# A change to a kernel

A Trainium2 kernel in raw Bass. Each change is traced through the code before it is run; then its result is given, and at the end why.

## The kernel

This version passes the check below. Parts that the changes do not touch are left out, as marked.

~~~python
import concourse.bass as bass
from concourse import mybir
from contextlib import ExitStack
F32 = mybir.dt.float32
I32 = mybir.dt.int32
ALU = mybir.AluOpType
ACT = mybir.ActivationFunctionType
AX = mybir.AxisListType
def later(n, least):
    return not isinstance(n, int) or n >= least
def gnn_program(nc, x, src, dst, edge_type, W1, b1, W2, b2, eps, Wrel, rel_bias, Wloop, out):
    N, D = x.shape
    E, = src.shape
    R = Wrel.shape[0]
    P = 128
    C = D // P
    KT = 8
    GE = KT * P
    NG = -(-E // GE)
    TAIL = E - (NG - 1) * GE
    TAIL_P = TAIL // KT
    NB = 2
    GB = NG // NB
    SLOTS = 4
# ... lines 25 to 38 stand in the diff
    NCH = R * D // 512
    RC = 512 // D
    assert NG == NB * GB and NG == SLOTS * ROUNDS and TAIL % KT == 0 and (NT - 1) % (2 * ST) == 0
    assert NOWHERE > N + W and NCH == 4 and C == 2
    h0_rows = nc.dram_tensor("h0_rows", (N, D), F32, kind="Internal").ap()
    msg_rows = nc.dram_tensor("msg_rows", (N, R * D), F32, kind="Internal").ap()
    msg_table = msg_rows.rearrange("n (r d) -> (n r) d", r=R)
    rest_rows = nc.dram_tensor("rest_rows", (N, D), F32, kind="Internal").ap()
    with ExitStack() as ctx:
        def sb(name, shape, dt=F32):
            return ctx.enter_context(nc.sbuf_tensor(name, shape, dt))
        def sem(name):
            return ctx.enter_context(nc.semaphore(name))
        sums = sb("sums", [P, C, ACC])
        rows = sb("rows", [P, SLOTS, KT, D])
# ... lines 54 to 59 stand in the diff
        base_i = sb("base_i", [P, NG], I32)
        check = sb("check", [P, 4])
        in_windows = sb("in_windows", [P, 1], I32)
        iota_i = sb("iota_i", [P, W], I32)
        iota_w = sb("iota_w", [P, W])
        window = sb("window", [P, W])
        part_i = sb("part_i", [P, 1], I32)
        part_f = sb("part_f", [P, 1])
        ident = sb("ident", [P, P])
        first = sb("first", [P, P])
        w1 = sb("w1", [P, C, D])
        w2 = sb("w2", [P, C, D])
        wrel = sb("wrel", [P, C, R, D])
        wloop = sb("wloop", [P, C, D])
        b1_c = sb("b1_c", [P, C])
        b2_r = sb("b2_r", [P, D])
        bias_r = sb("bias_r", [P, D])
        eps1 = sb("eps1", [P, 1])
        lneps = sb("lneps", [P, 1])
        xin = sb("xin", [P, 2, ST, D])
        h_out = sb("h_out", [P, 2, ST, D])
        stats = sb("stats", [P, 2, ST, 6])
        meanvar = sb("meanvar", [P, 2, ST, 2])
# ... lines 83 to 98 stand in the diff
        s_lists = sem("s_lists")
        s_float = sem("s_float")
        s_const = sem("s_const")
        s_iota = sem("s_iota")
        s_ident = sem("s_ident")
        s_weights = sem("s_weights")
        s_eps_in = sem("s_eps_in")
        s_eps = sem("s_eps")
        s_listT = sem("s_listT")
        s_listC = sem("s_listC")
# ... lines 109 to 111 left out
        s_viol = sem("s_viol")
        s_max = sem("s_max")
        s_maxT = sem("s_maxT")
        s_flag = sem("s_flag")
        s_xin = [sem(f"s_xin{n}") for n in range(2)]
# ... lines 117 to 122 left out
        s_h0t = sem("s_h0t")
        s_self = sem("s_self")
        s_h0st = [sem(f"s_h0st{n}") for n in range(2)]
        s_free = [sem(f"s_free{n}") for n in range(SLOTS)]
        s_idx = [sem(f"s_idx{n}") for n in range(SLOTS)]
        s_rows = [sem(f"s_rows{n}") for n in range(SLOTS)]
        s_onehot = sem("s_onehot")
        s_group = sem("s_group")
# ... lines 131 to 140 stand in the diff
        s_x1b = sem("s_x1b")
        s_stats3 = sem("s_stats3")
        s_mv3 = sem("s_mv3")
        s_std3 = sem("s_std3")
        s_rstd3 = sem("s_rstd3")
        s_shift3 = sem("s_shift3")
        s_h1 = sem("s_h1")
        s_h1tp = sem("s_h1tp")
        s_h1t = sem("s_h1t")
        s_msg = [sem(f"s_msg{n}") for n in range(NCH)]
# ... lines 151 to 163 stand in the diff
        def set_of(rows_ap, n):
            return rows_ap[bass.ds(n * ST * P, ST * P), :].rearrange(set_rows, p=P)
        @block.sync
        def _(sp):
            for n in range(2):
                sp.dma_start(xin[:, n], set_of(x, n)).then_inc(s_xin[n], 16)
            for to, of in ((eps1[:], eps.partition_broadcast(P)), (b2_r[:], b2.partition_broadcast(P)),
                           (bias_r[:], rel_bias.partition_broadcast(P)),
                           (w1[:], W1.rearrange("(k p) d -> p k d", p=P)),
# ... lines 173 to 176 left out
                sp.dma_start(to, of).then_inc(s_weights, 16)
            sp.dma_start(b1_c[:], b1.rearrange("(o p) -> p o", p=P), allow_slow_non_contiguous=True
                         ).then_inc(s_weights, 16)
            sp.wait_ge(s_pad, 1)
            for raw, flat in ((src_raw, src), (type_raw, edge_type), (dst_raw, dst)):
                g = 0
                for b, m in ((0, GB), (1, GB - 2), (1, 1)):
                    p0 = g - GB * b
                    sp.dma_start(raw[p0:p0 + m, b, :],
                                 flat[g * GE:(g + m) * GE].rearrange("(g e) -> g e", e=GE)).then_inc(s_lists, 16)
                    g += m
                sp.dma_start(raw[GB - 1:GB, 1, 0:TAIL],
                             flat[(NG - 1) * GE:E].rearrange("(g e) -> g e", g=1)).then_inc(s_lists, 16)
            def h0_set(i, n, s, tiles, then):
                sp.wait_ge(s_h0, n + 1)
# ... lines 192 to 255 stand in the diff
            nc.gpsimd.iota(part_i[:], pattern=[[0, 1]], base=0, channel_multiplier=1).then_inc(s_const, 1)
            nc.gpsimd.memset(src_raw, 0)
            nc.gpsimd.memset(type_raw, 0)
            nc.gpsimd.memset(dst_raw, NOWHERE).then_inc(s_pad, 1)
# ... lines 260 to 264 left out
            nc.gpsimd.tensor_scalar(to_msg_f, src_f, float(R), None, ALU.mult).then_inc(s_float, 1)
            pool.wait_ge(s_float, 3)
            nc.gpsimd.tensor_tensor(to_msg_f, to_msg_f, type_f, ALU.add).then_inc(s_float, 1)
            pool.wait_ge(s_float, 4)
            nc.gpsimd.tensor_copy(dst_f, dst_raw).then_inc(s_float, 1)
# ... lines 270 to 289 stand in the diff
            def h0_set(i, n, s, tiles):
                act.wait_ge(s_mv, n + 1)
                nc.scalar.activation(std[:, s, 0:tiles], meanvar[:, s, 0:tiles, 1], ACT.Sqrt,
                                     bias=lneps[:]).then_inc(s_std, 1)
                act.wait_ge(s_shift, n + 1)
                if later(n, 2):
                    act.wait_ge(s_h0t, n - 1)
                    act.wait_ge(s_h0st[s], 16 * i)
                for t in range(tiles):
                    last = nc.scalar.activation(h_out[:, s, t], xin[:, s, t], ACT.Relu,
                                                bias=shift[:, s, t:t + 1], scale=rstd[:, s, t:t + 1])
                last.then_inc(s_h0, 1)
# ... lines 302 to 304 left out
            with act.Fori(1, PAIRS) as i:
                for s in range(2):
                    h0_set(i, 2 * i + s, s, ST)
            h0_set(PAIRS, SETS, 0, 1)
            for n in range(3 * NB * 2):
                a, b, h = n // (NB * 2), n // 2 % NB, n % 2
                act.wait_ge(s_listT, n + 1)
                to = idx_all[:, a] if a < 2 else dst_all[:]
# ... lines 313 to 388 stand in the diff
                dve.wait_ge(s_xin[s], 16 * (i + 1))
                for t in range(tiles):
                    last = nc.vector.bn_stats(stats[:, s, t], xin[:, s, t])
                last.then_inc(s_stats, 1)
                dve.wait_ge(s_stats, n + 1)
                dve.sem_inc(s_pass["dve"], 1)
                for t in range(tiles):
                    last = nc.vector.bn_aggr(meanvar[:, s, t], stats[:, s, t])
                last.then_inc(s_mv, 1)
            def stage_norm(n, s, tiles):
                dve.wait_ge(s_std, n + 1)
                nc.vector.reciprocal(rstd[:, s, 0:tiles], std[:, s, 0:tiles]).then_inc(s_rstd, 1)
                dve.wait_ge(s_rstd, n + 1)
                nc.vector.scalar_tensor_tensor(out=shift[:, s, 0:tiles], in0=meanvar[:, s, 0:tiles, 0],
                                               scalar=-1.0, in1=rstd[:, s, 0:tiles],
                                               op0=ALU.mult, op1=ALU.mult).then_inc(s_shift, 1)
            def stage_self(n, s, tiles):
                at = n * (ST * P) if tiles == ST else LAST
                dve.wait_ge(s_h0t, n + 1)
                for c in range(C):
                    last = nc.vector.tensor_scalar(sums[:, c, bass.ds(at, tiles * P)],
                                                   bank[2 * s + c][:, 0:tiles * P], eps1[:], None, ALU.mult)
# ... lines 411 to 416 stand in the diff
            nc.vector.tensor_copy(iota_w[:], iota_i[:])
            nc.vector.tensor_copy(part_f[:], part_i[:]).then_inc(s_iota, 1)
            dve.wait_ge(s_iota, 2)
            nc.vector.memset(first[0:1, :], 1.0)
            nc.vector.tensor_scalar(ident[:], iota_w[:], part_f[:], None, ALU.is_equal).then_inc(s_ident, 1)
            dve.wait_ge(s_weights, 16 * NCONST)
# ... lines 423 to 440 left out
            nc.vector.tensor_copy(base_i[:], bank[0][:, 0:NG]).then_inc(s_base_c, 1)
            dve.wait_ge(s_base_c, 1)
            nc.vector.tensor_tensor(local[:, 0:NG], dst_all[:], base_f[:].unsqueeze(2).broadcast_to([P, NG, KT]),
                                    ALU.subtract).then_inc(s_local, 1)
            dve.wait_ge(s_local, 1)
            mid = onehot[:, 0:2].rearrange("p q k w -> p (q k w)")[:, 0:NG * KT].rearrange("p (g k) -> p g k", k=KT)
            nc.vector.tensor_scalar(mid, local[:, 0:NG], -(W - 1) / 2, None, ALU.add).then_inc(s_viol, 1)
            dve.wait_ge(s_viol, 1)
            nc.vector.tensor_reduce(check[:, 0:1], mid[:, 0:NG - 1], axis=AX.XY, op=ALU.max,
                                    apply_absolute_value=True)
            nc.vector.tensor_reduce(check[0:TAIL_P, 2:3], mid[0:TAIL_P, NG - 1], axis=AX.X, op=ALU.max,
# ... lines 452 to 463 stand in the diff
                    onehot[:, q], nodes.unsqueeze(1).broadcast_to([P, KT, W]),
                    dests.rearrange("p g k -> p (g k)").unsqueeze(2).broadcast_to([P, KT, W]), ALU.is_equal)
# ... lines 466 to 472 stand in the diff
                    with dve.Fori(0, ROUNDS) as i:
# ... lines 474 to 484 stand in the diff
                    with dve.Fori(0, ROUNDS) as i:
                        for b in range(SLOTS):
                            g = SLOTS * i + b
                            nc.vector.tensor_scalar(window[:], iota_w[:], -float(W), None, ALU.add
                                                    ).then_inc(s_window, 1)
                            with dve.Fori(0, NT) as w:
                                n = g * NT + w
                                dve.wait_ge(s_window, n + g + (layer * NG * (NT + 1) + 1))
                                nc.vector.tensor_scalar(window[:], window[:], float(W), None, ALU.add
                                                        ).then_inc(s_window, 1)
                                dve.wait_ge(s_window, n + g + (layer * NG * (NT + 1) + 2))
                                one_hots(0, window[:], dst_all[:, bass.ds(g, 1), :]).then_inc(s_onehot, 1)
                                dve.wait_ge(s_group, n + (done + 1))
                                dve.wait_ge(s_added, n + (done + FREE_BANKS))
                                add(0, w * W).then_inc(s_added, 1)
# ... lines 500 to 577 stand in the diff
                pe.sem_inc(s_free[b], 1)
            pe.wait_ge(s_ident, 1)
            def turn_h0(n, s, tiles):
                pe.wait_ge(s_h0, n + 1)
                if later(n, 2):
                    pe.wait_ge(s_self, n - 1)
                for t in range(tiles):
                    for c in range(C):
                        last = nc.tensor.transpose(bank[2 * s + c][:, t * P:(t + 1) * P],
                                                   h_out[:, s, t, c * P:(c + 1) * P], ident[:])
                last.then_inc(s_h0t, 1)
# ... lines 589 to 595 left out
            for flat, ready in ((src_f, 1), (to_msg_f, 4), (dst_f, 5)):
                pe.wait_ge(s_float, ready)
                for b in range(NB):
                    for h in range(2):
                        if n >= 4:
                            pe.wait_ge(s_listC, n - 3)
                        for k in range(4):
                            last = nc.tensor.transpose(bank[4 + n % 4][:, k * GB:(k + 1) * GB],
                                                       flat[0:GB, b, 4 * h + k:GE:KT], ident[0:GB, 0:GB])
                        last.then_inc(s_listT, 1)
                        n += 1
            pe.wait_ge(s_listC, n)
            pe.wait_ge(s_self, SETS + 1)
            nc.tensor.matmul(bank[0][:, 0:NG], first[:], dst_all[:, :, 0], start=True, stop=True
                             ).then_inc(s_base, 1)
# ... lines 611 to 617 stand in the diff
                    for c in range(C):
# ... lines 619 to 634 stand in the diff
                        for b in range(SLOTS):
                            g = SLOTS * i + b
                            with pe.Fori(0, NT) as w:
                                pe.wait_ge(s_rows[b], 16 * KT * i + 16 * KT * (layer * ROUNDS + 1))
# ... lines 639 to 720 stand in the diff
    import numpy as _np
    import concourse.bacc as _bacc
    from concourse import mybir as _mybir
# ... lines 724 to 734 left out
~~~

## The check

Each version is built for the chip and then run in the instruction-level simulator with its race detector on. The run must end, and the outputs must be finite and agree with the reference within bounds. A version can fail by a data race, a semaphore race, a deadlock, NaN or inf, wrong values, a read of memory that it has not written, or a refusal by the build. The simulator fills memory that was never written with NaN and refuses most reads of bytes that still belong to an earlier tile.

## Change 1, to the kernel above

~~~diff
--- before.py
+++ after.py
@@ -25,14 +25,18 @@
     ROUNDS = NG // SLOTS
     W = P
     NT = -(-N // P)
-    LAST = N - P
-    OVER = (NT - 1) * P - LAST
+    LAST = (NT - 1) * P
+    LEFT = N - LAST
+    SPLIT = LEFT // 16 * 16
+    EARLY = NT - 3
     ACC = N + W
     ST = 4
     SETS = (NT - 1) // ST
     PAIRS = SETS // 2
     FREE_BANKS = 2
     NCONST = 9
+    PLAN = 6
+    MSG_BANK = (5, 6, 7, 5)
     NOWHERE = 1 << 14
     HALF = 0.5 ** 0.5
     LN_EPS = 1e-5
@@ -54,6 +58,14 @@
         onehot = sb("onehot", [P, 2, KT, W])
         idx_all = sb("idx_all", [P, 2, NG, KT], I32)
         idx = sb("idx", [P, SLOTS, KT], I32)
+        ready = sb("ready", [1, NG])
+        ready_i = sb("ready_i", [1, NG], I32)
+        done_f = sb("done_f", [1, NG + 1])
+        tile_i = sb("tile_i", [1, NG + 1], I32)
+        turn_i = sb("turn_i", [1, NG], I32)
+        ones = sb("ones", [1, NG])
+        steps_back = sb("steps_back", [P, NG])
+        zeros = sb("zeros", [P, C, P])
         dst_all = sb("dst_all", [P, NG, KT])
         local = sb("local", [P, NG + 1, KT])
         base_f = sb("base_f", [P, NG])
@@ -83,16 +95,22 @@
         std = sb("std", [P, 2, ST])
         rstd = sb("rstd", [P, 2, ST])
         shift = sb("shift", [P, 2, ST])
-        hidden = sb("hidden", [P, 2, C, P])
-        x1 = sb("x1", [P, 2, D])
-        h1t = sb("h1t", [P, 2, C, P])
-        msg = sb("msg", [P, 2, R * D])
+        hidden = sb("hidden", [P, C, P])
+        x1 = sb("x1", [P, D])
+        h1t = sb("h1t", [P, C, P])
+        msg = sb("msg", [P, R * D])
+        turned = sb("turned", [P, C, P])
+        x_in = sb("x_in", [P, D])
+        x_b2 = sb("x_b2", [P, D])
+        x1_bias = sb("x1_bias", [P, D])
+        rest = sb("rest", [P, D])
+        h1 = sb("h1", [P, D])
+        out_sb = sb("out_sb", [P, D])
         room = [rows[:, n].rearrange("p k (b f) -> p (k b f)", b=1) for n in range(SLOTS)]
         def as_blocks(ap):
             return ap.rearrange("p (b e) -> p b e", b=NB)
         src_raw, type_raw, dst_raw = (as_blocks(room[n].bitcast(I32)) for n in (0, 1, 2))
         src_f, type_f, to_msg_f, dst_f = (as_blocks(room[n]) for n in (3, 0, 1, 0))
-        final = msg[:, :, 0:C * ST * P].rearrange("p s (c n) -> p s c n", c=C)
         psum = ctx.enter_context(nc.psum_tensor("psum", [P, 8, 512], F32))
         bank = [psum[:, n] for n in range(8)]
         s_pad = sem("s_pad")
@@ -131,10 +149,11 @@
         s_added = sem("s_added")
         s_window = sem("s_window")
         s_sums = sem("s_sums")
-        s_zero = sem("s_zero")
-        s_x3 = [sem(f"s_x3{n}") for n in range(2)]
+        s_plan = sem("s_plan")
+        s_x = sem("s_x")
         s_y1 = sem("s_y1")
         s_hid = sem("s_hid")
+        s_zero = sem("s_zero")
         s_y2 = sem("s_y2")
         s_xb = sem("s_xb")
         s_x1 = sem("s_x1")
@@ -151,13 +170,13 @@
         s_msgc = [sem(f"s_msgc{n}") for n in range(NCH)]
         s_loop = sem("s_loop")
         s_rest = sem("s_rest")
-        s_msgst = [sem(f"s_msgst{n}") for n in range(2)]
-        s_restst = [sem(f"s_restst{n}") for n in range(2)]
-        s_rin = [sem(f"s_rin{n}") for n in range(2)]
+        s_msgst = sem("s_msgst")
+        s_restst = sem("s_restst")
+        s_rin = sem("s_rin")
         s_fin = sem("s_fin")
         s_fint = sem("s_fint")
         s_out = sem("s_out")
-        s_outst = [sem(f"s_outst{n}") for n in range(2)]
+        s_outst = sem("s_outst")
         s_pass = {e: sem(f"s_pass_{e}") for e in ("pool", "act", "dve")}
         set_rows = "(t p) d -> p t d"
         block = ctx.enter_context(nc.Block())
@@ -192,64 +211,28 @@
                 if tiles == ST:
                     sp.dma_start(set_of(h0_rows, n), h_out[:, s]).then_inc(s_h0st[s], 16)
                 else:
-                    sp.dma_start(h0_rows[LAST + OVER:N, :], h_out[OVER:P, s, 0]).then_inc(s_h0st[s], 16)
+                    for a, z in ((0, SPLIT), (SPLIT, LEFT)):
+                        sp.dma_start(h0_rows[LAST + a:LAST + z, :], h_out[a:z, s, 0]).then_inc(s_h0st[s], 16)
                 if then == ST:
                     sp.dma_start(xin[:, s], set_of(x, n + 2)).then_inc(s_xin[s], 16)
                 elif then:
-                    sp.dma_start(xin[:, s, 0], x[LAST:N, :]).then_inc(s_xin[s], 16)
+                    sp.dma_start(xin[0:LEFT, s, 0], x[LAST:N, :]).then_inc(s_xin[s], 16)
             with sp.Fori(0, PAIRS - 1) as i:
                 for s in range(2):
                     h0_set(i, 2 * i + s, s, ST, ST)
             h0_set(PAIRS - 1, SETS - 2, 0, ST, 1)
             h0_set(PAIRS - 1, SETS - 1, 1, ST, 0)
             h0_set(PAIRS, SETS, 0, 1, 0)
-            def tile_x(j, s, at):
-                sp.dma_start(xin[:, s, 0], x[at:at + P, :] if isinstance(at, int) else x[bass.ds(at, P), :]
-                             ).then_inc(s_x3[s], 16)
-            def tile_out(j, s, at, skip=0):
-                here = (lambda a: a[at + skip:at + P, :]) if isinstance(at, int) else (
-                    lambda a: a[bass.ds(at, P), :])
-                for n in range(NCH):
-                    sp.wait_ge(s_msgc[n], j + 1)
-                sp.dma_start(here(msg_rows), msg[skip:P, s]).then_inc(s_msgst[s], 16)
-                sp.wait_ge(s_rest, j + 1)
-                sp.dma_start(here(rest_rows), xin[skip:P, s, 3]).then_inc(s_restst[s], 16)
-            sp.wait_ge(s_h0t, SETS + 1)
-            tile_x(0, 0, 0)
-            sp.wait_ge(s_xb, 1)
-            tile_x(1, 1, P)
-            with sp.Fori(0, (NT - 3) // 2) as i:
-                for s in range(2):
-                    sp.wait_ge(s_xb, 2 * i + s + 2)
-                    tile_x(2 * i + s + 2, s, (2 * i + s + 2) * P)
-                    tile_out(2 * i + s, s, (2 * i + s) * P)
-            sp.wait_ge(s_xb, NT - 1)
-            tile_x(NT - 1, 0, LAST)
-            tile_out(NT - 3, 0, (NT - 3) * P)
-            tile_out(NT - 2, 1, (NT - 2) * P)
-            tile_out(NT - 1, 0, LAST, OVER)
-            def out_set(n, s, tiles, then):
-                sp.wait_ge(s_out, n + 1)
-                if tiles == ST:
-                    sp.dma_start(set_of(out, n), h_out[:, s]).then_inc(s_outst[s], 16)
-                else:
-                    sp.dma_start(out[LAST + OVER:N, :], h_out[OVER:P, s, 0]).then_inc(s_outst[s], 16)
-                if then == ST:
-                    sp.dma_start(xin[:, s], set_of(rest_rows, n + 2)).then_inc(s_rin[s], 16)
-                elif then:
-                    sp.dma_start(xin[:, s, 0], rest_rows[LAST:N, :]).then_inc(s_rin[s], 16)
-            sp.wait_ge(s_restst[0], 16 * (NT + 1) // 2)
-            sp.wait_ge(s_restst[1], 16 * (NT // 2))
-            for n in range(2):
-                sp.dma_start(xin[:, n], set_of(rest_rows, n)).then_inc(s_rin[n], 16)
-            with sp.Fori(0, PAIRS - 1) as i:
-                for s in range(2):
-                    out_set(2 * i + s, s, ST, ST)
-            out_set(SETS - 2, 0, ST, 1)
-            out_set(SETS - 1, 1, ST, 0)
-            out_set(SETS, 0, 1, 0)
-            sp.wait_ge(s_outst[0], 16 * (PAIRS + 1))
-            sp.wait_ge(s_outst[1], 16 * PAIRS)
+            def feed(layer):
+                with sp.Fori(0, ROUNDS) as i:
+                    for b in range(SLOTS):
+                        sp.wait_ge(s_free[b], i + (layer * ROUNDS + 1))
+                        sp.dma_start(idx[:, b], idx_all[:, layer, bass.ds(SLOTS * i + b, 1), :].rearrange(
+                            "p g k -> p (g k)")).then_inc(s_idx[b], 16)
+            sp.wait_ge(s_listC, 4)
+            feed(0)
+            sp.wait_ge(s_listC, 8)
+            feed(1)
         @block.gpsimd
         def _(pool):
             nc.gpsimd.iota(iota_i[:], pattern=[[1, W]], base=0, channel_multiplier=0)
@@ -270,20 +253,18 @@
             def gather(layer, table):
                 with pool.Fori(0, ROUNDS) as i:
                     for b in range(SLOTS):
-                        pool.wait_ge(s_idx[b], i + (layer * ROUNDS + 1))
+                        pool.wait_ge(s_idx[b], 16 * i + 16 * (layer * ROUNDS + 1))
                         pool.sem_inc(s_pass["pool"], 1)
                         for k in range(KT):
                             pool.indirect_dma_start(
                                 out=rows[:, b, k], out_offset=None, in_=table,
                                 in_offset=bass.IndirectOffsetOnAxis(ap=idx[:, b, k:k + 1], axis=0),
                             ).then_inc(s_rows[b], 16)
-            pool.wait_ge(s_h0st[0], 16 * (PAIRS + 1))
+            pool.wait_ge(s_h0st[0], 16 * (PAIRS + 2))
             pool.wait_ge(s_h0st[1], 16 * PAIRS)
+            pool.wait_ge(s_listT, 12)
             gather(0, h0_rows)
-            pool.wait_ge(s_y1, NT)
-            nc.gpsimd.memset(sums[:], 0.0).then_inc(s_zero, 1)
-            pool.wait_ge(s_msgst[0], 16 * (NT + 1) // 2)
-            pool.wait_ge(s_msgst[1], 16 * (NT // 2))
+            pool.wait_ge(s_msgst, 16 * (NT + 1))
             gather(1, msg_table)
         @block.scalar
         def _(act):
@@ -313,76 +294,76 @@
                 nc.scalar.copy(to[:, b * GB:(b + 1) * GB, 4 * h:4 * h + 4].rearrange("p g k -> p k g"),
                                bank[4 + n % 4][:, 0:4 * GB].rearrange("p (k g) -> p k g", k=4)
                                ).then_inc(s_listC, 1)
-            act.wait_ge(s_listC, 12)
-            def feed(layer):
+            act.wait_ge(s_weights, 16 * NCONST)
+            act.wait_ge(s_plan, PLAN)
+            early = act.value_load(tile_i[0:1, NG:NG + 1], min_val=0, max_val=EARLY)
+            act.dma_start(x_in[:], x[0:P, :]).then_inc(s_x, 16)
+            def load(to, rows_ap, j, count):
+                if isinstance(j, int) and j == NT - 1:
+                    act.dma_start(to[0:LEFT], rows_ap[LAST:N, :]).then_inc(count, 16)
+                elif not isinstance(j, int) or j < NT:
+                    act.dma_start(to[:], rows_ap[bass.ds(j * P, P), :]).then_inc(count, 16)
+            def store(rows_ap, j, of, count):
+                if isinstance(j, int) and j == NT - 1:
+                    for a, z in ((0, SPLIT), (SPLIT, LEFT)):
+                        act.dma_start(rows_ap[LAST + a:LAST + z, :], of[a:z]).then_inc(count, 16)
+                else:
+                    act.dma_start(rows_ap[bass.ds(j * P, P), :], of[:]).then_inc(count, 16)
+            def messages(j, n):
+                act.wait_ge(s_msg[n], j + 1)
+                nc.scalar.copy(msg[:, 512 * n:512 * (n + 1)], bank[MSG_BANK[n]]).then_inc(s_msgc[n], 1)
+            def dense(j, g, done):
+                act.wait_ge(s_y1, j + 1)
+                for o in range(C):
+                    last = nc.scalar.activation(hidden[:, o], bank[4][:, o * P:(o + 1) * P], ACT.Relu,
+                                                bias=b1_c[:, o:o + 1])
+                last.then_inc(s_hid, 1)
+                nc.scalar.copy(sums[:, :, bass.ds(j * P, P)], zeros[:]).then_inc(s_zero, 1)
+                act.wait_ge(s_mv3, j + 1)
+                nc.scalar.activation(std[:, 0, 0:1], meanvar[:, 0, 0, 1:2], ACT.Sqrt,
+                                     bias=lneps[:]).then_inc(s_std3, 1)
+                act.wait_ge(s_xb, j + 1)
+                load(x_in, x, j + 1, s_x)
+                act.wait_ge(s_shift3, j + 1)
+                nc.scalar.activation(h1[:], x1[:], ACT.Relu, bias=shift[:, 0, 0:1], scale=rstd[:, 0, 0:1]
+                                     ).then_inc(s_h1, 1)
+                act.wait_ge(s_h1tp, j + 1)
+                nc.scalar.copy(h1t[:], bank[4][:, 0:C * P].rearrange("p (c n) -> p c n", c=C)
+                               ).then_inc(s_h1t, 1)
+                act.wait_ge(s_msgst, 16 * j)
+                messages(j, 0)
+                messages(j, 2)
+                for n in range(NCH):
+                    act.wait_ge(s_msgc[n], j + 1)
+                store(msg_rows, j, msg, s_msgst)
+                act.wait_ge(s_rest, j + 1)
+                store(rest_rows, j, rest, s_restst)
+            def finish(j, g, done):
+                if g is not None:
+                    act.wait_ge(s_added, g + (done + FREE_BANKS))
+                act.sem_inc(s_pass["act"], 1)
+                nc.scalar.copy(turned[:], sums[:, :, bass.ds(j * P, P)]).then_inc(s_fin, 1)
+                act.wait_ge(s_out, j + 1)
+                store(out, j, out_sb, s_outst)
+                load(rest, rest_rows, j + 1, s_rin)
+            def tiles(layer, work):
                 with act.Fori(0, ROUNDS) as i:
                     for b in range(SLOTS):
-                        act.wait_ge(s_free[b], i + (layer * ROUNDS + 1))
-                        act.sem_inc(s_pass["act"], 1)
-                        nc.scalar.copy(idx[:, b], idx_all[:, layer, bass.ds(SLOTS * i + b, 1), :].rearrange(
-                            "p g k -> p (g k)")).then_inc(s_idx[b], 1)
-            feed(0)
-            act.wait_ge(s_weights, 16 * NCONST)
-            def front(j, s):
-                act.wait_ge(s_y1, j + 1)
-                if later(j, 2):
-                    act.wait_ge(s_y2, j - 1)
-                for o in range(C):
-                    last = nc.scalar.activation(hidden[:, s, o], bank[4][:, o * P:(o + 1) * P], ACT.Relu,
-                                                bias=b1_c[:, o:o + 1])
-                last.then_inc(s_hid, 1)
-            def norm(j, s):
-                act.wait_ge(s_mv3, j + 1)
-                nc.scalar.activation(std[:, s, 0:1], meanvar[:, s, 0, 1:2], ACT.Sqrt,
-                                     bias=lneps[:]).then_inc(s_std3, 1)
-                act.wait_ge(s_shift3, j + 1)
-                if later(j, 2):
-                    act.wait_ge(s_h1tp, j - 1)
-                nc.scalar.activation(h_out[:, s, 0], x1[:, s], ACT.Relu,
-                                     bias=shift[:, s, 0:1], scale=rstd[:, s, 0:1]).then_inc(s_h1, 1)
-            def turned(j, s):
-                act.wait_ge(s_h1tp, j + 1)
-                if later(j, 2):
-                    act.wait_ge(s_loop, j - 1)
-                nc.scalar.copy(h1t[:, s], bank[6][:, 0:C * P].rearrange("p (c n) -> p c n", c=C)
-                               ).then_inc(s_h1t, 1)
-            def messages(j, s, r, n):
-                act.wait_ge(s_msg[n], j + 1)
-                if later(r, 1):
-                    act.wait_ge(s_msgst[s], 16 * r)
-                nc.scalar.copy(msg[:, s, 512 * n:512 * (n + 1)], bank[n][:]).then_inc(s_msgc[n], 1)
-            def step(i, j, s):
-                front(j, s)
-                if later(j, 1):
-                    messages(j - 1, 1 - s, i - 1 + s, 0)
-                norm(j, s)
-                if later(j, 1):
-                    messages(j - 1, 1 - s, i - 1 + s, 2)
-                turned(j, s)
-            for s in range(2):
-                step(0, s, s)
-            step(1, 2, 0)
-            step(1, 3, 1)
-            with act.Fori(2, NT // 2) as i:
-                for s in range(2):
-                    step(i, 2 * i + s, s)
-            step(NT // 2, NT - 1, 0)
-            messages(NT - 1, 0, NT // 2, 0)
-            messages(NT - 1, 0, NT // 2, 2)
-            feed(1)
-            def to_turn(n, s, tiles):
-                if later(n, 2):
-                    act.wait_ge(s_fint, n - 1)
-                    act.sem_inc(s_pass["act"], 1)
-                at = n * (ST * P) if tiles == ST else LAST
-                nc.scalar.copy(final[:, s, :, 0:tiles * P], sums[:, :, bass.ds(at, tiles * P)]).then_inc(s_fin, 1)
-            act.wait_ge(s_sums, 2)
-            for s in range(2):
-                to_turn(s, s, ST)
-            with act.Fori(1, PAIRS) as i:
-                for s in range(2):
-                    to_turn(2 * i + s, s, ST)
-            to_turn(SETS, 0, 1)
+                        g = SLOTS * i + b
+                        turn = act.value_load(turn_i[0:1, bass.ds(g, 1)], min_val=0, max_val=1)
+                        with act.If(turn == 1):
+                            j = act.value_load(tile_i[0:1, bass.ds(g, 1)], min_val=0, max_val=EARLY)
+                            work(j, g, layer * NG)
+                act.wait_ge(s_sums, layer + 1)
+                with act.Fori(early, NT - 2) as j:
+                    work(j, None, 0)
+                for j in (NT - 2, NT - 1):
+                    work(j, None, 0)
+            tiles(0, dense)
+            act.wait_ge(s_restst, 16 * (NT + 1))
+            load(rest, rest_rows, 0, s_rin)
+            tiles(1, finish)
+            act.wait_ge(s_outst, 16 * (NT + 1))
         @block.vector
         def _(dve):
             def stage_in(i, n, s, tiles):
@@ -411,6 +392,9 @@
                 last.then_inc(s_self, 1)
             nc.vector.memset(lneps[:], LN_EPS)
             nc.vector.memset(first[:], 0.0)
+            nc.vector.memset(zeros[:], 0.0)
+            nc.vector.memset(ones[:], 1.0)
+            nc.vector.memset(done_f[:], 0.0)
             nc.vector.memset(local[:, NG], -1.0)
             nc.vector.memset(sums[:, :, N:ACC], 0.0).then_inc(s_iota, 1)
             dve.wait_ge(s_const, 1)
@@ -452,12 +436,36 @@
                                     apply_absolute_value=True).then_inc(s_viol, 1)
             dve.wait_ge(s_viol, 2)
             nc.vector.tensor_tensor(check[0:TAIL_P, 0:1], check[0:TAIL_P, 0:1], check[0:TAIL_P, 2:3],
-                                    ALU.max).then_inc(s_max, 1)
+                                    ALU.max).then_inc(s_viol, 1)
+            nc.vector.tensor_tensor(steps_back[:, 0:NG - 1], base_f[:, 0:NG - 1], base_f[:, 1:NG],
+                                    ALU.subtract).then_inc(s_viol, 1)
+            dve.wait_ge(s_viol, 4)
+            nc.vector.tensor_reduce(check[:, 3:4], steps_back[:, 0:NG - 1], axis=AX.X, op=ALU.max
+                                    ).then_inc(s_viol, 1)
+            dve.wait_ge(s_viol, 5)
+            nc.vector.scalar_tensor_tensor(out=check[:, 0:1], in0=check[:, 3:4], scalar=float(W),
+                                           in1=check[:, 0:1], op0=ALU.mult, op1=ALU.max).then_inc(s_max, 1)
             dve.wait_ge(s_maxT, 1)
             nc.vector.tensor_reduce(check[0:1, 1:2], bank[1][0:1, 0:P], axis=AX.X, op=ALU.max).then_inc(s_max, 1)
             dve.wait_ge(s_max, 2)
             nc.vector.tensor_scalar(in_windows[0:1, :], check[0:1, 1:2], W / 2, None, ALU.is_lt).then_inc(s_flag, 1)
+            nc.vector.tensor_scalar(ready_i[:], base_i[0:1, :], W.bit_length() - 1, None, ALU.arith_shift_right
+                                    ).then_inc(s_plan, 1)
+            dve.wait_ge(s_plan, 1)
+            nc.vector.tensor_scalar(ready[:], ready_i[:], float(EARLY), None, ALU.min).then_inc(s_plan, 1)
+            dve.wait_ge(s_plan, 2)
             dve.wait_ge(s_flag, 1)
+            nc.vector.tensor_copy(check[0:1, 2:3], in_windows[0:1, :]).then_inc(s_plan, 1)
+            dve.wait_ge(s_plan, 3)
+            nc.vector.tensor_scalar(ready[:], ready[:], check[0:1, 2:3], None, ALU.mult).then_inc(s_plan, 1)
+            dve.wait_ge(s_plan, 4)
+            nc.vector.tensor_tensor_scan(out=done_f[:, 1:NG + 1], data0=ones[:], data1=ready[:], initial=0.0,
+                                         op0=ALU.add, op1=ALU.min).then_inc(s_plan, 1)
+            dve.wait_ge(s_plan, 5)
+            nc.vector.tensor_copy(tile_i[:], done_f[:])
+            nc.vector.tensor_tensor(turn_i[:], done_f[:, 1:NG + 1], done_f[:, 0:NG], ALU.subtract
+                                    ).then_inc(s_plan, 1)
+            dve.wait_ge(s_plan, PLAN)
             windowed = dve.value_load(in_windows[0:1, 0:1], min_val=0, max_val=1)
             def one_hots(q, nodes, dests):
                 return nc.vector.tensor_tensor(
@@ -466,7 +474,8 @@
             def add(q, at):
                 cols = sums[:, :, bass.ds(at, W)]
                 return nc.vector.tensor_tensor(cols, cols, psum[:, 2 * q:2 * q + C, 0:W], ALU.add)
-            def accumulate(layer):
+            early = dve.value_load(tile_i[0:1, NG:NG + 1], min_val=0, max_val=EARLY)
+            def accumulate(layer, before, after):
                 with dve.If(windowed == 1):
                     done = layer * NG
                     one_hots(0, iota_w[:], local[:, 0:1, :]).then_inc(s_onehot, 1)
@@ -474,11 +483,17 @@
                         for b in range(SLOTS):
                             g, q = SLOTS * i + b, b % 2
                             at = dve.value_load(base_i[0:1, bass.ds(g, 1)], min_val=0, max_val=N - 1)
+                            turn = dve.value_load(turn_i[0:1, bass.ds(g, 1)], min_val=0, max_val=1)
+                            j = dve.value_load(tile_i[0:1, bass.ds(g, 1)], min_val=0, max_val=EARLY)
                             one_hots(1 - q, iota_w[:], local[:, bass.ds(g + 1, 1), :]).then_inc(s_onehot, 1)
+                            with dve.If(turn == 1):
+                                before(j)
                             dve.wait_ge(s_group, g + (done + 1))
                             dve.sem_inc(s_free[b], 1)
                             dve.wait_ge(s_added, g + (done + FREE_BANKS))
                             add(q, at).then_inc(s_added, 1)
+                            with dve.If(turn == 1):
+                                after(j)
                     dve.wait_ge(s_added, done + NG + FREE_BANKS)
                 with dve.Else():
                     done = layer * NG * NT
@@ -500,78 +515,50 @@
                             dve.sem_inc(s_free[b], 1)
                     dve.wait_ge(s_added, done + NG * NT + FREE_BANKS)
                 dve.sem_inc(s_sums, 1)
+                with dve.Fori(early, NT) as j:
+                    before(j)
+                    after(j)
             dve.wait_ge(s_self, SETS + 1)
             dve.sem_inc(s_added, FREE_BANKS)
-            accumulate(0)
-            def front(i, j, s):
-                dve.wait_ge(s_x3[s], 16 * (i + 1))
-                nc.vector.tensor_tensor(xin[:, s, 1], xin[:, s, 0], b2_r[:], ALU.add).then_inc(s_xb, 1)
-            def normed(j, s):
+            def dense_before(j):
+                dve.wait_ge(s_x, 16 * j + 16)
+                nc.vector.tensor_tensor(x_b2[:], x_in[:], b2_r[:], ALU.add).then_inc(s_xb, 1)
                 dve.wait_ge(s_xb, j + 1)
                 dve.wait_ge(s_y2, j + 1)
-                nc.vector.tensor_tensor(x1[:, s], xin[:, s, 1], bank[5][:, 0:D], ALU.add).then_inc(s_x1, 1)
+                nc.vector.tensor_tensor(x1[:], x_b2[:], bank[4][:, C * P:C * P + D], ALU.add).then_inc(s_x1, 1)
                 dve.wait_ge(s_x1, j + 1)
-                nc.vector.bn_stats(stats[:, s, 0], x1[:, s]).then_inc(s_stats3, 1)
+                nc.vector.bn_stats(stats[:, 0, 0], x1[:]).then_inc(s_stats3, 1)
                 dve.wait_ge(s_stats3, j + 1)
                 dve.sem_inc(s_pass["dve"], 1)
-                nc.vector.bn_aggr(meanvar[:, s, 0], stats[:, s, 0]).then_inc(s_mv3, 1)
+                nc.vector.bn_aggr(meanvar[:, 0, 0], stats[:, 0, 0]).then_inc(s_mv3, 1)
                 dve.wait_ge(s_std3, j + 1)
-                nc.vector.reciprocal(rstd[:, s, 0:1], std[:, s, 0:1]).then_inc(s_rstd3, 1)
+                nc.vector.reciprocal(rstd[:, 0, 0:1], std[:, 0, 0:1]).then_inc(s_rstd3, 1)
                 dve.wait_ge(s_rstd3, j + 1)
-                nc.vector.scalar_tensor_tensor(out=shift[:, s, 0:1], in0=meanvar[:, s, 0, 0:1], scalar=-1.0,
-                                               in1=rstd[:, s, 0:1], op0=ALU.mult, op1=ALU.mult
+                nc.vector.scalar_tensor_tensor(out=shift[:, 0, 0:1], in0=meanvar[:, 0, 0, 0:1], scalar=-1.0,
+                                               in1=rstd[:, 0, 0:1], op0=ALU.mult, op1=ALU.mult
                                                ).then_inc(s_shift3, 1)
-            def messages(j, s, r, n):
+                nc.vector.tensor_tensor(x1_bias[:], x1[:], bias_r[:], ALU.add).then_inc(s_x1b, 1)
+            def messages(j, n):
                 dve.wait_ge(s_msg[n], j + 1)
-                if later(r, 1):
-                    dve.wait_ge(s_msgst[s], 16 * r)
-                nc.vector.tensor_copy(msg[:, s, 512 * n:512 * (n + 1)], bank[n]).then_inc(s_msgc[n], 1)
-            def rest(j, s, r):
-                nc.vector.tensor_tensor(xin[:, s, 2], x1[:, s], bias_r[:], ALU.add).then_inc(s_x1b, 1)
+                nc.vector.tensor_copy(msg[:, 512 * n:512 * (n + 1)], bank[MSG_BANK[n]]).then_inc(s_msgc[n], 1)
+            def dense_after(j):
+                dve.wait_ge(s_msgst, 16 * j)
+                messages(j, 1)
                 dve.wait_ge(s_x1b, j + 1)
+                dve.wait_ge(s_restst, 16 * j)
                 dve.wait_ge(s_loop, j + 1)
-                if later(r, 1):
-                    dve.wait_ge(s_restst[s], 16 * r)
-                nc.vector.scalar_tensor_tensor(out=xin[:, s, 3], in0=bank[7][:, 0:D], scalar=HALF,
-                                               in1=xin[:, s, 2], op0=ALU.mult, op1=ALU.add).then_inc(s_rest, 1)
-            def step(i, j, s):
-                front(i, j, s)
-                if later(j, 1):
-                    messages(j - 1, 1 - s, i - 1 + s, 1)
-                normed(j, s)
-                if later(j, 1):
-                    messages(j - 1, 1 - s, i - 1 + s, 3)
-                    rest(j - 1, 1 - s, i - 1 + s)
-            for i in range(2):
-                for s in range(2):
-                    step(i, 2 * i + s, s)
-            with dve.Fori(2, NT // 2) as i:
-                for s in range(2):
-                    step(i, 2 * i + s, s)
-            step(NT // 2, NT - 1, 0)
-            messages(NT - 1, 0, NT // 2, 1)
-            messages(NT - 1, 0, NT // 2, 3)
-            rest(NT - 1, 0, NT // 2)
-            dve.wait_ge(s_zero, 1)
-            accumulate(1)
-            def finish(i, n, s, tiles):
-                dve.wait_ge(s_rin[s], 16 * (i + 1))
-                if later(i, 1):
-                    dve.wait_ge(s_outst[s], 16 * i)
-                dve.wait_ge(s_fint, n + 1)
-                for h in range(0, tiles, 2):
-                    m = min(2, tiles - h)
-                    last = nc.vector.scalar_tensor_tensor(
-                        out=h_out[:, s, h:h + m].rearrange("p t d -> p (t d)"),
-                        in0=bank[2 * s + h // 2][:, 0:m * D], scalar=HALF,
-                        in1=xin[:, s, h:h + m].rearrange("p t d -> p (t d)"), op0=ALU.mult, op1=ALU.add)
-                last.then_inc(s_out, 1)
-            for s in range(2):
-                finish(0, s, s, ST)
-            with dve.Fori(1, PAIRS) as i:
-                for s in range(2):
-                    finish(i, 2 * i + s, s, ST)
-            finish(PAIRS, SETS, 0, 1)
+                nc.vector.scalar_tensor_tensor(out=rest[:], in0=bank[4][:, C * P:C * P + D], scalar=HALF,
+                                               in1=x1_bias[:], op0=ALU.mult, op1=ALU.add).then_inc(s_rest, 1)
+                messages(j, 3)
+            accumulate(0, dense_before, dense_after)
+            def finish(j):
+                dve.wait_ge(s_rin, 16 * j + 16)
+                dve.wait_ge(s_outst, 16 * j)
+                dve.wait_ge(s_fint, j + 1)
+                nc.vector.scalar_tensor_tensor(out=out_sb[:], in0=bank[5][:, 0:D], scalar=HALF,
+                                               in1=rest[:], op0=ALU.mult, op1=ALU.add).then_inc(s_out, 1)
+            dve.wait_ge(s_zero, NT)
+            accumulate(1, lambda j: None, finish)
         @block.tensor
         def _(pe):
             for b in range(SLOTS):
@@ -611,7 +598,7 @@
             pe.wait_ge(s_max, 1)
             nc.tensor.matmul(bank[1][0:1, 0:P], check[:, 0:1], ident[:], start=True, stop=True
                              ).then_inc(s_maxT, 1)
-            pe.wait_ge(s_flag, 1)
+            pe.wait_ge(s_plan, PLAN)
             windowed = pe.value_load(in_windows[0:1, 0:1], min_val=0, max_val=1)
             def window_sums(b, q):
                 for k in range(KT):
@@ -619,16 +606,24 @@
                         last = nc.tensor.matmul(bank[2 * q + c][:, 0:W], rows[:, b, k, c * P:(c + 1) * P],
                                                 onehot[:, q, k], start=k == 0, stop=k == KT - 1)
                 return last
-            def accumulate(layer):
+            early = pe.value_load(tile_i[0:1, NG:NG + 1], min_val=0, max_val=EARLY)
+            def accumulate(layer, before, after):
                 with pe.If(windowed == 1):
                     done = layer * NG
                     with pe.Fori(0, ROUNDS) as i:
                         for b in range(SLOTS):
                             g = SLOTS * i + b
+                            turn = pe.value_load(turn_i[0:1, bass.ds(g, 1)], min_val=0, max_val=1)
+                            j = pe.value_load(tile_i[0:1, bass.ds(g, 1)], min_val=0, max_val=EARLY)
+                            with pe.If(turn == 1):
+                                pe.wait_ge(s_added, g + (done + FREE_BANKS))
+                                before(j)
                             pe.wait_ge(s_rows[b], 16 * KT * i + 16 * KT * (layer * ROUNDS + 1))
                             pe.wait_ge(s_onehot, g + (layer * (NG + 1) + 1))
                             pe.wait_ge(s_added, g + (done + 1))
                             window_sums(b, b % 2).then_inc(s_group, 1)
+                            with pe.If(turn == 1):
+                                after(j)
                 with pe.Else():
                     done = layer * NG * NT
                     with pe.Fori(0, ROUNDS) as i:
@@ -639,82 +634,53 @@
                                 pe.wait_ge(s_onehot, g * NT + w + (done + 1))
                                 pe.wait_ge(s_added, g * NT + w + (done + FREE_BANKS))
                                 window_sums(b, 0).then_inc(s_group, 1)
-            accumulate(0)
-            pe.wait_ge(s_sums, 1)
+                pe.wait_ge(s_sums, layer + 1)
+                with pe.Fori(early, NT) as j:
+                    before(j)
+                    after(j)
             pe.wait_ge(s_weights, 16 * NCONST)
-            def messages(j, s, n):
-                if later(j, 1):
-                    pe.wait_ge(s_msgc[n], j)
+            def dense_before(j):
+                pe.wait_ge(s_rest, j)
+                for o in range(C):
+                    for k in range(C):
+                        last = nc.tensor.matmul(bank[4][:, o * P:(o + 1) * P], w1[:, k, o * P:(o + 1) * P],
+                                                sums[:, k, bass.ds(j * P, P)], start=k == 0, stop=k == C - 1)
+                last.then_inc(s_y1, 1)
+                pe.wait_ge(s_hid, j + 1)
                 for k in range(C):
-                    last = nc.tensor.matmul(bank[n], h1t[:, s, k],
+                    last = nc.tensor.matmul(bank[4][:, C * P:C * P + D], hidden[:, k], w2[:, k],
+                                            start=k == 0, stop=k == C - 1)
+                last.then_inc(s_y2, 1)
+            def messages(j, n):
+                for k in range(C):
+                    last = nc.tensor.matmul(bank[MSG_BANK[n]], h1t[:, k],
                                             wrel[:, k, RC * n:RC * (n + 1)].rearrange("p r d -> p (r d)"),
                                             start=k == 0, stop=k == C - 1)
                 last.then_inc(s_msg[n], 1)
-            def loop(j, s):
-                if later(j, 1):
-                    pe.wait_ge(s_rest, j)
+            def dense_after(j):
+                pe.wait_ge(s_h1, j + 1)
+                for c in range(C):
+                    last = nc.tensor.transpose(bank[4][:, c * P:(c + 1) * P], h1[:, c * P:(c + 1) * P], ident[:])
+                last.then_inc(s_h1tp, 1)
+                pe.wait_ge(s_h1t, j + 1)
+                for n, before in ((0, 3), (1, 1), (2, 2)):
+                    pe.wait_ge(s_msgc[before], j)
+                    messages(j, n)
                 for k in range(C):
-                    last = nc.tensor.matmul(bank[7][:, 0:D], h1t[:, s, k], wloop[:, k],
+                    last = nc.tensor.matmul(bank[4][:, C * P:C * P + D], h1t[:, k], wloop[:, k],
                                             start=k == 0, stop=k == C - 1)
                 last.then_inc(s_loop, 1)
-            def back(j, s):
-                for n in (2, 3):
-                    messages(j, s, n)
-                loop(j, s)
-            def step(j, s, at):
-                if later(j, 1):
-                    pe.wait_ge(s_hid, j)
-                for o in range(C):
-                    for k in range(C):
-                        last = nc.tensor.matmul(bank[4][:, o * P:(o + 1) * P], w1[:, k, o * P:(o + 1) * P],
-                                                sums[:, k, bass.ds(at, P)], start=k == 0, stop=k == C - 1)
-                last.then_inc(s_y1, 1)
-                if later(j, 1):
-                    pe.wait_ge(s_h1t, j)
-                    for n in (0, 1):
-                        messages(j - 1, 1 - s, n)
-                pe.wait_ge(s_hid, j + 1)
-                if later(j, 1):
-                    pe.wait_ge(s_x1, j)
-                for k in range(C):
-                    last = nc.tensor.matmul(bank[5][:, 0:D], hidden[:, s, k], w2[:, k],
-                                            start=k == 0, stop=k == C - 1)
-                last.then_inc(s_y2, 1)
-                if later(j, 1):
-                    back(j - 1, 1 - s)
-                pe.wait_ge(s_h1, j + 1)
+                pe.wait_ge(s_msgc[0], j + 1)
+                messages(j, 3)
+            accumulate(0, dense_before, dense_after)
+            def finish(j):
+                pe.wait_ge(s_fin, j + 1)
+                pe.wait_ge(s_out, j)
                 for c in range(C):
-                    last = nc.tensor.transpose(bank[6][:, c * P:(c + 1) * P], h_out[:, s, 0, c * P:(c + 1) * P],
-                                               ident[:])
-                last.then_inc(s_h1tp, 1)
-            for j in range(4):
-                step(j, j % 2, j * P)
-            with pe.Fori(2, NT // 2) as i:
-                for s in range(2):
-                    step(2 * i + s, s, (2 * i + s) * P)
-            step(NT - 1, 0, LAST)
-            pe.wait_ge(s_h1t, NT)
-            for n in (0, 1):
-                messages(NT - 1, 0, n)
-            back(NT - 1, 0)
-            for n in range(NCH):
-                pe.wait_ge(s_msgc[n], NT)
-            accumulate(1)
-            def turn_sums(n, s, tiles):
-                pe.wait_ge(s_fin, n + 1)
-                if later(n, 2):
-                    pe.wait_ge(s_out, n - 1)
-                for t in range(tiles):
-                    for c in range(C):
-                        last = nc.tensor.transpose(bank[2 * s + t // 2][:, (t % 2 * C + c) * P:][:, 0:P],
-                                                   final[:, s, c, t * P:(t + 1) * P], ident[:])
+                    last = nc.tensor.transpose(bank[5][:, c * P:(c + 1) * P], turned[:, c], ident[:])
                 last.then_inc(s_fint, 1)
-            for s in range(2):
-                turn_sums(s, s, ST)
-            with pe.Fori(1, PAIRS) as i:
-                for s in range(2):
-                    turn_sums(2 * i + s, s, ST)
-            turn_sums(SETS, 0, 1)
+            pe.wait_ge(s_msgc[3], NT)
+            accumulate(1, lambda j: None, finish)
 _INS = ['x', 'src', 'dst', 'edge_type_8', 'L0_gnn_W1', 'L0_gnn_b1', 'L0_gnn_W2', 'L0_gnn_b2', 'L0_gnn_eps',
         'L1_gnn_weight', 'L1_gnn_h_bias', 'L1_gnn_loop_weight']
 def kernel(**inputs):
~~~

### Trace

**Step 1. The hunks in order.**
- Constants: `LAST` becomes `(NT-1)*P`; `LEFT`, `SPLIT`, `EARLY`, `PLAN`, `MSG_BANK` are new.
- SBUF: the plan rows, `zeros` and single-tile buffers `x_in`, `x_b2`, `x1_bias`, `rest`, `h1`, `turned`, `out_sb` are added. `hidden`, `x1`, `h1t`, `msg` lose their pair dimension.
- Semaphores: several pairs become single, and `s_plan`, `s_x` are new.
- SP: the tile traffic goes and `feed` arrives, as DMA into `idx`.
- Pool: `s_idx` is counted in 16s; `s_listT` is awaited; the memset of `sums` goes.
- ACT: `dense`, `finish`, `tiles`, with its own loads and stores.
- DVE: the plan, `before`/`after` hooks, `dense_*`, `finish`.
- PE: the same hooks; bank 4 for the dense work, banks 5 to 7 for messages, bank 5 for `finish`.

**Step 2. The plan.** `ready_i = base_i >> 7`, clipped to `NT-3`. The scan gives `done[g+1] = min(done[g]+1, ready[g])`. Example: ready 0,0,1,1,2 gives done 0,0,0,1,1,2, so turns fall at g=2 (tile 0) and g=4 (tile 1). A turn means `j+1 <= base(g)>>7`, hence `base(g) >= (j+1)*128`. Could a falling base give a turn of -1 or a late add to tile j? `steps_back` yields at least 1, times 128, above the limit `W/2`, so `in_windows` is 0 and `ready` is multiplied to 0. The other group bases cannot fall. The turn stays in 0..1.

**Step 3. Plan semaphores.** The increments are ready_i, min, flag copy, multiply, scan and turn_i: six, equal to `PLAN`. `tile_i` has no increment, but it precedes `turn_i` on the strict-FIFO DVE (the Trainium skill's PSUM page calls that queue strict FIFO); only other engines and the later loads use it, after 6. `s_viol` reaches 3 (max), 4 (steps) and 5 (reduce); each consumer waits for 4 or 5. `check[:, 3:4]` is written by the reduce before its read. `done_f[:, 0:1]` comes from the memset ordered by `s_iota` 2. If the shift immediate were encoded as a float, the saturating shift would give ready 0, which merely disables early tiles.

**Step 4. Last set of h0.** `xin[0:LEFT, 0, 0]` is loaded, while statistics read 128 rows. Set SETS-2 filled the other rows of slot 0, so they are finite. `stage_self` now writes columns up to `LAST+P`, beyond N, with stale finite values; it also overlaps the pad memset. That memset increments `s_iota`, and DVE waits for 2, so the writes are ordered. These extra columns become node rows `LEFT..127` of the last tile, and every store uses `[0:SPLIT]` and `[SPLIT:LEFT]`. `s_h0st[0]` totals PAIRS+2 DMAs, as awaited. If LEFT were a multiple of 16, one of those DMAs would be empty; N is not printed, so this remains open.

**Step 5. Feed and gather.** `s_listC` 4 covers `idx_all[:, 0]`, and 8 covers `[:, 1]`. The `idx` slot is rewritten only after `s_free[b]`, which follows the group's matmul and thus its gather. One DMA per slot is in flight, and Pool waits for 16, then 32. The old wait on list copies protected `rows`, which holds the raw lists. Is it replaced? `pool.wait_ge(s_listT, 12)` comes after all list transposes have read them, and the last cast precedes `s_float` 5. The second gather waits `16*(NT+1)`: NT-1 stores plus two. Matches.

**Step 6. Early tile against adds.** `s_added` starts at 2; after group g-1 it is g+2. PE waits `g + done + FREE_BANKS` before `before(j)`, so y1 sees every add to tile j. ACT zeroes the tile after `s_y1`; DVE's add g touches columns from `(j+1)*128`, which is disjoint. The remaining tiles start after `s_sums`. Layer 1 waits `s_zero` NT. The final zero copy covers `LAST..LAST+127`, including step 4's stale columns. Pad columns after that only receive zeros.

**Step 7. Can the engines block each other at a turn?** DVE posts one-hot g+1, then needs y2. PE needs only add g-1, `s_rest` j and ACT's hidden before y2. DVE produces shift; ACT produces h1. PE meanwhile does window g, whose one-hot exists and whose rows depend on SP and Pool, not ACT. PE then transposes, ACT copies `h1t`, PE issues messages 0, 1, 2 and loop, and waits `s_msgc[0]`, which ACT supplies without needing message 3. DVE drains 1, does rest, then drains message 3. ACT stores. At j=0 all backward waits are zero; a middle tile waits `16*j` for exactly j stores; j=NT-1 waits for `16*(NT-1)`. No cycle.

**Step 8. PSUM.** Bank 4: y1 waits `s_rest` j; ACT reads; y2 waits `s_hid`; DVE reads; transposes wait `s_h1`, which follows x1; ACT reads; loop follows `s_h1t`; DVE reads and gives `s_rest`. No two engines overlap in it. A start flag clears bits only over finished groups. Bank 5: message 0 waits for the drain of 3, message 3 for the drain of 0. Banks 6 and 7 wait for their own previous drains. Windows keep banks 0 to 3. `finish` starts after `s_msgc[3] >= NT` and then waits `s_out` j. Closed by those waits.

**Step 9. Single buffers.** `h1t` for j+1: ACT has waited all four `s_msgc`, so message 3, and the earlier loop matmul, are complete. `hidden`: y2 precedes `s_mv3`. `x1`, `rstd` and `shift` for j+1 follow y2(j+1), after ACT's h1(j). `x1_bias` is protected through `s_rest` to y1(j+1). `x_in` reloads after `s_xb`. `msg` and `rest` writers wait for `16*j`. `turned` is rewritten after `s_out`. `rest` reloads after `s_out`, and its first reload follows `s_restst` `16*(NT+1)`. `out_sb` waits `s_outst`. The DMAs in flight on each count are not mixed before an intermediate wait; the doubled ones occur only at the end.

**Step 10. Loop ends.** ACT's register loop runs `early..NT-3`, so it always has a trip, and loads at most tile NT-2. The integer j=NT-2 then loads LEFT rows, and j=NT-1 loads nothing. DVE and PE run to NT-1. Without windows, early is 0 and no turn is taken, so ACT never uses its windowed count.

**Step 11. Build matters.** Halving the pair buffers frees 11 KiB; the eight new D-wide buffers take 8 KiB and the plan about 28·NG bytes, so growth is small. DVE's layer-1 `before` leaves an empty `If` body, and more values are loaded into registers; nothing printed shows either refused. The scan's operands are SBUF rows on one partition, legal for VectorE.

**Step 12. Weighing.** No certain fault appears. The riskiest new access is ACT clearing `sums` while DVE adds to it; PE's `s_added` wait before y1, together with `base >= (j+1)*128`, closes it. Remaining doubt lies in the unprinted N and in builder limits. The forecast is a pass.

Verdict before the run: it passes the check (chance of passing: 80 in 100).

### Result

The version passed the check.

## Why change 1 passed

A near version failed with a data race:

~~~text
PsumBankConflict: PSUM bank conflict (core 0): DVE READ(psum) and the earlier PE WRITE(psum) both use PSUM bank 4, partitions 0-31, and nothing orders them: the earlier instruction is PE instruction #4134 and engine DVE is only synchronized with PE instructions through #4128.
Prior Instruction I-3375 :  PE Matmult out=[dt.float32@psum_set+2176:[[4096, 128], [1, 128]]] in=[dt.float32@sums_set:R[PE_tmp_3371][[12756, 128], [1, 128]], dt.float32@w1_set+384:[[512, 128], [1, 128]]] start_tensor_calc=False stop_tensor_calc=True tile_size=(128, 128) tile_position=(0, 0)  update:S[s_y1]++1
[cut]
~~~

From that version to this one:

~~~diff
--- before.py
+++ after.py
@@ -641,4 +641,5 @@
             pe.wait_ge(s_weights, 16 * NCONST)
             def dense_before(j):
+                pe.wait_ge(s_rest, j)
                 for o in range(C):
                     for k in range(C):
@@ -646,5 +647,4 @@
                                                 sums[:, k, bass.ds(j * P, P)], start=k == 0, stop=k == C - 1)
                 last.then_inc(s_y1, 1)
-                pe.wait_ge(s_rest, j)
                 pe.wait_ge(s_hid, j + 1)
                 for k in range(C):
~~~

The delicate place is PSUM bank 4, which carries y1, y2, the transposes of `h1` and the loop product. DVE's last read of it for a tile is `in0=bank[4][:, C * P:C * P + D]`, which increments `s_rest`. In this version `dense_before` opens with `pe.wait_ge(s_rest, j)`, so y1 of the next tile cannot be written while that read runs.

The near version had the same wait after the y1 matmuls, just before y2. That still protected the columns that y2 overwrites, but y1 goes to other columns of the same bank. The message names a y1 matmul: it updates `s_y1`, reads `w1_set`, and writes at `psum_set+2176`, which is 4·512 + 128, the `o` = 1 half. It is set against an unordered DVE read of bank 4. The part of the message shown here does not print the reading instruction; the loop read that feeds `rest` is likely, since it is the one the moved wait covers.

The rule is in the message, and the Trainium skill's PSUM page agrees: two engines on one bank and quadrant collide even at disjoint columns. The other uses of bank 4 in the dense work are ordered by `s_y1`, `s_hid`, `s_y2`, `s_h1`, `s_h1tp`, `s_h1t` and `s_loop`.

The trace in hindsight. The forecast was right. Step 8 decided it: "y1 waits `s_rest` j" is the line that the near version lacked at that place. Step 12 ranked the clearing of `sums` as riskier, and the run pair does not test that.

Step 4's open doubt is settled by the message: the `sums` stride 12756 is 2·6378, so N = 6250, `LEFT` = 106 and `SPLIT` = 96, and neither part is empty. Step 11's builder doubts, the empty `If` body and the register loads, are settled by the pass. Step 3's remark on how the shift immediate is encoded was a guess, and the pass alone does not settle it, since either case could pass. Its reliance on FIFO order for `tile_i` is also not settled for a chip.

To carry over. When several products share one PSUM bank, check that the wait for the last reader stands before the first write to any column of the bank, not merely before the write that reuses the reader's columns.
